# A change to a kernel

A Trainium2 kernel in raw Bass. Each change is traced through the code before it is run; then its result is given, and at the end why.

## The kernel

This version passes the check below. Parts that the changes do not touch are left out, as marked.

~~~python
from collections import deque
import numpy as np
import concourse.bass as bass
from concourse import mybir
# ... lines 5 to 11 stand in the diff
W2ROW = 2048 + 256 + 8
U = 128
EPS = 1e-5
# ... lines 15 to 17 left out
    def wait_ge(self, sem, n):
        if n > self.passed.get(id(sem), 0):
            self.passed[id(sem)] = n
            self.e.wait_ge(sem, n)
class Chain:
    def __init__(self, sem, w):
        self.sem, self.w, self.n = sem, w, 0
    def up(self):
        self.n += 1
        return 1
    def hold(self):
        self.w.wait_ge(self.sem, self.n)
class Arena:
    def __init__(self, nc, at):
        self.nc, self.at = nc, at
    def __call__(self, name, shape, dt):
        size = int(np.prod(shape[1:])) * 4
        t = self.nc.alloc_sbuf_tensor_at(name, shape, dt, offset=self.at)
        self.at += (size + 31) // 32 * 32
        return t
# ... lines 38 to 68 left out
def build(nc, A, OUT):
# ... lines 70 to 76 left out
    def sem(name):
        return nc.alloc_semaphore(name)
    base = nc.sbuf_base if isinstance(nc.sbuf_base, int) else nc.sbuf_base()
    keep = Arena(nc, (base + 31) // 32 * 32)
    PS = [nc.alloc_psum_tensor(f"ps{i}", [128, 512], fp32) for i in range(8)]
    xs = nc.dram_tensor("xs_scratch", (NTF * TF, 256), fp32).ap()
    ys = nc.dram_tensor("ys_scratch", (NTF * TF, 256), fp32).ap()
    qd = [nc.dram_tensor(f"q_scratch{i}", (2, 256, 256), fp32).ap() for i in range(2)]
# ... lines 85 to 91 stand in the diff
    iota256, mask2, erev = CST[:, 384:640], CST[:, 640:642], CST[:, 648:656]
    k256, tidx, pidx, tie = CST[:, 656:672], CST[:, 672:672 + NTF], CST[:, 712:713], CST[:, 720:976]
    gmask = CST[:, 713:717]
# ... lines 95 to 104 left out
    x_v = A["x"].rearrange("(t p) d -> p t d", p=128)
# ... lines 106 to 108 left out
    def flat(z):
        return z.rearrange("p a b -> p (a b)")
# ... lines 111 to 113 left out
    def stats_dve(e, w, k, t0, n, mv, r, src):
# ... lines 115 to 124 left out
        e.tensor_scalar(v, mv[:, t0:t0 + n, 1], EPS, None, ALU.add).then_inc(s_st, 1)
# ... lines 126 to 128 left out
        e.tensor_scalar(r.bitcast(i32), u.bitcast(i32), -1, 0x5f3759df, ALU.mult, ALU.add).then_inc(s_st, 1)
    def newton_pool(e, w, k, t0, n, r):
        v, u, r = LTMP[:, k % 2 * 2, 0:n], LTMP[:, k % 2 * 2 + 1, 0:n], r[:, t0:t0 + n]
        w.wait_ge(s_st, 5 * k + 5)
        for j in range(3):
            w.wait_ge(s_nw, 12 * k + 4 * j)
            e.tensor_tensor(u, r, r, ALU.mult).then_inc(s_nw, 1)
            w.wait_ge(s_nw, 12 * k + 4 * j + 1)
            e.tensor_tensor(u, u, v, ALU.mult).then_inc(s_nw, 1)
            w.wait_ge(s_nw, 12 * k + 4 * j + 2)
            e.tensor_scalar(u, u, -0.5, 1.5, ALU.mult, ALU.add).then_inc(s_nw, 1)
            w.wait_ge(s_nw, 12 * k + 4 * j + 3)
            e.tensor_tensor(r, r, u, ALU.mult).then_inc(s_nw, 1)
# ... lines 142 to 145 left out
    s_end = sem("phase_end")
    def phase_end(e, w, n):
        e.drain().then_inc(s_end, 1)
        w.wait_ge(s_end, 5 * n)
    class Attn:
# ... lines 151 to 162 left out
        def max_dve(self, e, w, u):
            for x in range(2):
# ... lines 165 to 167 left out
                e.tensor_reduce(self.NM[:, u % 4, 2 * x:2 * x + 2], PS[SB[n % 3]][:, :].rearrange("p (h j) -> p h j", h=2),
                                AX.X, ALU.max, negate=True).then_inc(self.s_mx, 1)
        def exp_act(self, e, w, u):
            for x in range(2):
# ... lines 172 to 175 left out
                for y in range(2):
                    c = 2 * x + y
                    i = e.activation(self.P[u % 4][:, c, :], PS[SB[n % 3]][:, y * 256:y * 256 + 256], ACT.Exp,
                                     bias=self.NM[:, u % 4, c:c + 1], accum_out=self.SM[:, u % 4, c:c + 1])
# ... lines 180 to 184 left out
        def norm_pool(self, e, w, u):
# ... lines 186 to 188 left out
            e.tensor_tensor(p, p, self.RS[:, u % 4, :].unsqueeze(2).to_broadcast([128, 4, 256]), ALU.mult).then_inc(self.s_pn, 1)
        def turn_pe(self, e, w, u):
            for h in range(2):
                w.wait_ge(self.s_pn, u + 1)
                w.wait_ge(self.s_tv, 2 * u + h - 1)
                for jt in range(2):
                    for lt in range(2):
                        c0 = jt * 256 + lt * 128
# ... lines 197 to 199 left out
        def turn_act(self, e, w, u, pv_before):
            for h in range(2):
                w.wait_ge(self.s_tr, 2 * u + h + 1)
                w.wait_ge(self.s_pv, pv_before)
                e.activation(self.PT[u % 4][h][:, :], PS[TB[h]][:, :], ACT.Copy).then_inc(self.s_tv, 1)
    mem = Arena(nc, base1)
# ... lines 206 to 227 left out
    mem_w = Arena(nc, base1 + WKV_AT - 16 * 1024)
    assert mem.at <= mem_w.at
    WS = mem_w("WS", [128, 2, 2048], fp32)
    W1K = [mem_w(f"W1K{i}", [128, 2, 2048], f32r) for i in range(2)]
# ... lines 232 to 238 stand in the diff
    d_cd = [sem(f"d_cd{i}") for i in range(2)]
    s_xn, s_xt, s_qm, s_q = sem("xn0"), sem("xnt0"), sem("qmm0"), sem("qhl0")
    s_cm, s_am, s_ix, s_oh, s_ohm, s_gm = (sem(n) for n in ("ckvmm", "argmm", "argix", "onehot", "onehotT", "memmm"))
# ... lines 242 to 259 left out
    def pe_l0(e, w):
        for s in seq0:
# ... lines 262 to 265 left out
            if step == "s":
# ... lines 267 to 270 left out
                _, ready, at = m0(("mk", b))
                w.wait_ge(ready, at + 1)
# ... lines 273 to 298 left out
            elif step == "q":
                _, ready, at = m0(("xt", b))
                w.wait_ge(d_w0_w1, 48)
                w.wait_ge(ready, at + 1)
# ... lines 303 to 316 left out
            elif step == "am":
                _, ready, at = m0(("q", b))
                w.wait_ge(ready, at + 1)
# ... lines 320 to 332 left out
            elif step == "mk":
                for of in ("oh", "kv"):
                    _, ready, at = m0((of, b))
                    w.wait_ge(ready, at + 1)
# ... lines 337 to 344 left out
            elif step == "o":
                w.wait_ge(a0.s_ot, 4 * b + 4)
                w.wait_ge(free, before)
                for lt in range(2):
                    for g in range(4):
                        i = e.matmul(M[:, lt * 256:lt * 256 + 256], OT[k][:, g, lt * 128:lt * 128 + 128], WC[:, g, :],
# ... lines 351 to 357 stand in the diff
            b, k = n, n % 2
            if step in ("xt", "q", "kv", "am", "oh", "mk", "o"):
# ... lines 360 to 370 left out
            elif step == "x":
                w.wait_ge(s_nw, newton_done(stat0["ln", b // 4]))
                w.wait_ge(s_xt, b)
                for lt in range(2):
                    i = normal(e, XN[:, lt, :], X[:, 2 * b + lt, :], 2 * b + lt, MV, RSTD)
# ... lines 376 to 382 stand in the diff
                w.wait_ge(s_qm, b)
                e.tensor_copy(flat(XNT[:, :, :]), M[:, :]).then_inc(free, 1)
            elif step == "q":
                w.wait_ge(s_qm, b + 1)
                w.wait_ge(s_am, b)
                e.tensor_scalar(flat(QT[:, :, :]), M[:, :], 0.25, None, ALU.mult).then_inc(free, 1)
                w.wait_ge(free, before + 1)
                w.wait_ge(d_qw, 32 * b)
                e.tensor_copy(flat(QH[:, :, :]), flat(QT[:, :, :])).then_inc(s_q, 1)
                w.wait_ge(s_q, 2 * b + 1)
                e.tensor_tensor(flat(QL[:, :, :]), flat(QT[:, :, :]), flat(QH[:, :, :]).bitcast(fp32), ALU.subtract).then_inc(s_q, 1)
            elif step == "kv":
                w.wait_ge(s_cm, b + 1)
                w.wait_ge(s_gm, b)
                e.tensor_copy(flat(CKV[:, :, :]), M[:, 0:288]).then_inc(free, 1)
# ... lines 398 to 413 left out
            elif step == "oh":
                w.wait_ge(s_ohm, b + 1)
                w.wait_ge(s_gm, b)
                e.tensor_copy(flat(OHT[:, :, :]), M[:, :]).then_inc(free, 1)
# ... lines 418 to 430 left out
            elif step == "o":
                w.wait_ge(s_wo, b + 1)
                xv = flat(X[:, 2 * b:2 * b + 2, :])
                e.tensor_tensor(xv, xv, M[:, :], ALU.add).then_inc(free, 1)
# ... lines 435 to 442 left out
    def pool_l0(e, w):
# ... lines 444 to 447 left out
        for step, n in seq0:
# ... lines 449 to 455 left out
            elif step == "kv":
                at = split_at[b]
                w.wait_ge(d_ct[k], 16 * (b // 2 + 1))
                w.wait_ge(d_cd[k], 32 * (b // 2))
                e.tensor_copy(CHL[k][0][:, :], flat(CT[k][:, :, :])).then_inc(s_spl, 1)
                w.wait_ge(s_spl, at + 1)
                e.tensor_tensor(CHL[k][1][:, :], flat(CT[k][:, :, :]), CHL[k][0][:, :].bitcast(fp32), ALU.subtract).then_inc(s_spl, 1)
                if 2 <= b < 10:
                    ws, hi, lo = (flat(z[:, :, :])[:, 512 * (b - 2):512 * (b - 1)] for z in (WS, *W1K))
                    w.wait_ge(d_ws_wr_wc1, 16)
                    e.tensor_copy(hi, ws).then_inc(s_spl, 1)
                    w.wait_ge(s_spl, at + 3)
# ... lines 468 to 474 stand in the diff
        for b in range(2):
            e.dma_start(CT[b][:, :, :], ctx_v[:, :, b * 256:b * 256 + 256]).then_inc(d_ct[b], 16)
        for step, n in seq0:
# ... lines 478 to 488 left out
            elif step == "kv":
                w.wait_ge(s_spl, split_at[b] + 2)
                for j in range(2):
                    e.dma_start(ctd[b, j], CHL[k][j][:, :].bitcast(fp32)).then_inc(d_cd[k], 16)
# ... lines 493 to 499 stand in the diff
                    w.wait_ge(d_zero, 16 * (b - 3))
                    e.dma_start(xs_z[:, m * (b - 3):m * (b - 2), :], ZERO[:, :].unsqueeze(1).to_broadcast([128, m, 256])).then_inc(d_zero, 16)
# ... lines 502 to 508 left out
    mem = Arena(nc, base1)
# ... lines 510 to 521 left out
    mem = Arena(nc, base1 + FFN_AT)
# ... lines 523 to 546 left out
    def kv_pe(e, w, b):
        w.wait_ge(d_kc[b % 3], 16 * (b // 3 + 1))
        c = [CHR[b % 3][:, j, :].rearrange("p (a b) -> p a b", a=2) for j in range(2)]
        for n in range(8):
# ... lines 551 to 553 left out
            if n < 4:
                for h in range(2):
                    c0 = (2 * n + h) * 128
# ... lines 557 to 560 left out
            else:
                jt, c0 = (n - 4) // 2, 1024 + n % 2 * 512
# ... lines 563 to 567 left out
    def pe_route(e, w):
# ... lines 569 to 590 left out
        e.matmul(PS[1][:, 0:256], ones, flat(v3("C")), start=True, stop=True).then_inc(s_cum, 1)
        for b in range(3, 16):
            kv_pe(e, w, b)
    def act_route(e, w):
        for b in range(16):
            w.wait_ge(s_rt, b + 1)
            w.wait_ge(s_rl, b - 1)
            e.activation(flat(XT2[b % 2][:, :, :]), PS[b % 2][:, :], ACT.Copy).then_inc(s_rx, 1)
        w.wait_ge(s_lg, 1)
        e.activation(flat(v3("E")), flat(v3("L")), ACT.Exp).then_inc(s_le, 1)
        for t in range(128):
            w.wait_ge(s_kvm, t + 1)
            w.wait_ge(d_ks[t // 2 % 4], 32 * (t // 8))
            e.activation(KVS[t % 8][:, :], PS[KVB[t % 5]][:, :], ACT.Copy).then_inc(s_kve, 1)
    def sp_route(e, w):
        e.dma_start(WR[:, :, :], A["wr0"]).then_inc(d_ws_wr_wc1, 16)
# ... lines 607 to 619 left out
    def dve_route(e, w):
# ... lines 621 to 627 left out
        e.tensor_copy(flat(v3("L")), PS[6][:, 0:256]).then_inc(s_chain, c.up())
        c.hold()
        e.tensor_reduce(r32["mx"][:, :], v3("L"), AX.X, ALU.max).then_inc(s_chain, c.up())
# ... lines 631 to 633 left out
        e.tensor_reduce(r32["s"][:, :], v3("E"), AX.X, ALU.add).then_inc(s_chain, c.up())
        c.hold()
        e.reciprocal(r32["s"][:, :], r32["s"][:, :]).then_inc(s_chain, c.up())
        c.hold()
        e.tensor_tensor(v3("P"), v3("E"), b8("s"), ALU.mult).then_inc(s_chain, c.up())
        for k, oh in ((0, "O1"), (1, "O2")):
            top = W12[:, k, :]
            c.hold()
            e.tensor_reduce(top, v3("P"), AX.X, ALU.max).then_inc(s_chain, c.up())
            c.hold()
            e.tensor_tensor(v3("EQ"), v3("P"), top.unsqueeze(2).to_broadcast([128, 32, 8]), ALU.is_equal).then_inc(s_chain, c.up())
            c.hold()
            e.tensor_tensor(v3("EQ"), v3("EQ"), over_t(erev), ALU.mult).then_inc(s_chain, c.up())
            c.hold()
            e.tensor_reduce(r32["i"][:, :], v3("EQ"), AX.X, ALU.max).then_inc(s_chain, c.up())
            c.hold()
            e.tensor_tensor(v3(oh), over_t(erev), b8("i"), ALU.is_equal).then_inc(s_chain, c.up())
# ... lines 651 to 656 left out
        e.tensor_copy(flat(v3("T")), PS[1][:, 0:256]).then_inc(s_chain, c.up())
# ... lines 658 to 725 left out
    mem = Arena(nc, base1)
    XR = [mem(f"XR{i}", [128, 2, 256], fp32) for i in range(3)]
    XRP = [[mem(f"XRP{i}{j}", [128, 512], f32r) for j in range(2)] for i in range(2)]
    HF = [mem(f"HF{i}", [128, 512], fp32) for i in range(2)]
    HP = [[mem(f"HP{i}{j}", [128, 8, 256], f32r) for j in range(2)] for i in range(2)]
# ... lines 731 to 738 left out
    def pe_ffn(e, w):
# ... lines 740 to 747 left out
        def up(i):
            for p in range(4):
                w.wait_ge(s_xrp, 2 * i + 2)
                w.wait_ge(s_w1l, 4 * i + 4)
                w.wait_ge(s_ge, 4 * i + p - 3)
                for hh in range(2):
                    hc = 2 * p + hh
                    for cc in range(2):
                        for n, (wi, xi) in enumerate(PAIRS):
                            m = e.matmul(PS[p][:, hh * 256:hh * 256 + 256],
                                         W1P[i % 2][wi][:, cc * 1024 + hc * 128:cc * 1024 + hc * 128 + 128],
                                         XRP[i % 2][xi][:, cc * 256:cc * 256 + 256],
                                         start=(cc == 0 and n == 0), stop=(cc == 1 and n == 2))
                m.then_inc(s_um, 1)
        def down(i):
            k = i % 2
            w.wait_ge(s_hp, 8 * i + 8)
            w.wait_ge(s_w2l, 4 * i + 4)
            w.wait_ge(s_ye, i - 1)
            for s in range(2):
                for hc in range(8):
                    for n, (hi, wi) in enumerate(PAIRS):
                        m = e.matmul(PS[4 + k][:, s * 256:s * 256 + 256], HP[k][hi][:, hc, s * 128:s * 128 + 128],
                                     W2P[k][wi][:, hc * 256:hc * 256 + 256],
                                     start=(hc == 0 and n == 0), stop=(hc == 7 and n == 2))
            m.then_inc(s_ym, 1)
# ... lines 774 to 781 left out
    def act_ffn(e, w):
# ... lines 783 to 789 left out
        for i in range(NTF):
            for p in range(4):
# ... lines 792 to 794 left out
                for hh in range(2):
                    hc = 2 * p + hh
                    m = e.activation(HF[p % 2][:, hh * 256:hh * 256 + 256], PS[p][:, hh * 256:hh * 256 + 256], ACT.Gelu,
                                     bias=WE2[i % 2][:, 2304 + hc:2305 + hc])
# ... lines 799 to 807 left out
    def dve_ffn(e, w):
        def turn(i):
            hi, lo = XRP[i % 2]
# ... lines 811 to 816 left out
        for i in range(-1, NTF):
            j = i + 1
            if j < NTF:
                for p in range(4):
                    n = 4 * j + p
                    hi, lo = (flat(z[:, 2 * p:2 * p + 2, :]) for z in HP[j % 2])
# ... lines 823 to 877 left out
    mem = Arena(nc, base1)
# ... lines 879 to 890 left out
    WT = [mem(f"WT{i}", [128, 2048], fp32) for i in range(2)]
    mem.at = attn_at
# ... lines 893 to 922 left out
    def pe_l1(e, w):
        for s in seq1:
# ... lines 925 to 927 left out
            if step == "s":
                b, p = n // 8, n % 8
                _, ready, at = m1(("q", b, p // 2))
# ... lines 931 to 960 left out
            elif step == "q":
# ... lines 962 to 964 left out
                for j in range(2):
                    c0 = (2 * s[2] + j) * 128
# ... lines 967 to 981 left out
    def dve_l1(e, w):
        def c_add(b):
            for j, n in enumerate((0, 2, 1, 3)):
# ... lines 985 to 988 left out
                e.scalar_tensor_tensor(X[:, t, :], GY[n][:, :], W12[:, k, t:t + 1], X[:, t, :], ALU.mult, ALU.add).then_inc(s_ca, 1)
# ... lines 990 to 1001 left out
        for i in range(2):
            for n in range(2):
                scale = 1.0 if i else 0.125
                ws, hi, lo = (z[:, 1024 * n:1024 * n + 1024] for z in (WT[i], *(flat(z[:, :, :]) for z in (W1O if i else W1Q))))
                w.wait_ge(s_wh, 2 * i + n + 1)
                e.scalar_tensor_tensor(lo, ws, scale, hi.bitcast(fp32), ALU.mult, ALU.subtract).then_inc(s_wl, 1)
        for s in seq1:
# ... lines 1009 to 1015 left out
            elif step == "pv":
                hi, lo = (z[:, n % 8, :] for z in OT1[n // 8 % 2])
                w.wait_ge(a1.s_pv, n + 1)
                w.wait_ge(s_om, 2 * (n // 8 - 1))
                e.tensor_copy(hi, PS[OB][:, 0:256]).then_inc(a1.s_ot, 1)
                w.wait_ge(a1.s_ot, 2 * n + 1)
                e.tensor_tensor(lo, PS[OB][:, 0:256], hi.bitcast(fp32), ALU.subtract).then_inc(a1.s_ot, 1)
# ... lines 1023 to 1026 left out
            elif step == "p1":
                w.wait_ge(s_nw, newton_done(stat1["m", n]))
                w.wait_ge(s_xs, n)
                for lt in range(2):
                    t = 2 * n + lt
                    normal(e, XN1[:, lt, :], X[:, t, :], t, MV, RSTD).then_inc(s_xn1, 1)
                    w.wait_ge(s_xn1, 4 * n + 2 * lt + 1)
                    normal(e, XN1[:, lt, :], XN1[:, lt, :], t, MV2, RSTD2).then_inc(s_xn1, 1)
            elif step == "p1b":
# ... lines 1036 to 1043 left out
                e.tensor_copy(flat(XNP[0][:, :, :]), flat(XN1[:, :, :])).then_inc(s_xh, 1)
            elif step == "q":
                hi, lo = (flat(z[:, 2 * s[2]:2 * s[2] + 2, :]) for z in Q1)
                w.wait_ge(s_qh, 4 * n + s[2] + 1)
                e.tensor_tensor(lo, M[:, :], hi.bitcast(fp32), ALU.subtract).then_inc(free, 1)
            elif step == "o":
# ... lines 1050 to 1054 left out
                e.tensor_tensor(TMP1[:, 0:256], M[:, 0:256], BO[:, :], ALU.add).then_inc(free, 1)
                w.wait_ge(free, before + 1)
                w.wait_ge(s_tanh, 1)
                e.scalar_tensor_tensor(xv, TMP1[:, 0:256], TG[:, 1:2], xv, ALU.mult, ALU.add).then_inc(s_xa, 1)
# ... lines 1059 to 1061 left out
    def act_l1(e, w):
        for i in range(2):
            w.wait_ge(d_wt[i], 16)
            for n in range(2):
                hi = flat((W1O if i else W1Q)[0][:, :, :])[:, 1024 * n:1024 * n + 1024]
                e.activation(hi, WT[i][:, 1024 * n:1024 * n + 1024], ACT.Copy, scale=1.0 if i else 0.125).then_inc(s_wh, 1)
        w.wait_ge(d_w0_w1, 96)
        e.activation(TG[:, 1:2], TG[:, 0:1], ACT.Tanh).then_inc(s_tanh, 1)
        for s in seq1:
# ... lines 1071 to 1075 left out
            elif step == "q":
                M, _, _ = m1(s)
                w.wait_ge(s_qm1, 4 * n + s[2] + 1)
                w.wait_ge(a1.s_sc, keys_read(n, s[2]))
                e.activation(flat(Q1[0][:, 2 * s[2]:2 * s[2] + 2, :]), M[:, :], ACT.Copy).then_inc(s_qh, 1)
            elif step == "kk":
                w.wait_ge(d_kl, 16 * (n + 1))
                w.wait_ge(a1.s_sc, keys_read(n, s[2]))
                e.activation(flat(K1[0][:, 2 * s[2]:2 * s[2] + 2, :]), KS[:, 512 * s[2]:512 * s[2] + 512], ACT.Copy).then_inc(s_kh, 1)
    def pool_l1(e, w):
# ... lines 1086 to 1095 left out
        for s in seq1:
# ... lines 1097 to 1111 left out
            elif step == "kk":
                hi, lo = (flat(z[:, 2 * s[2]:2 * s[2] + 2, :]) for z in K1)
                w.wait_ge(s_kh, 4 * n + s[2] + 1)
                e.tensor_tensor(lo, KS[:, 512 * s[2]:512 * s[2] + 512], hi.bitcast(fp32), ALU.subtract).then_inc(s_kl, 1)
    def sp_l1(e, w):
        e.dma_start(GB[:, :, :], A["gb"]).then_inc(d_w0_w1, 16)
        e.dma_start(BO[:, :], A["bo"].to_broadcast([128, 256])).then_inc(d_w0_w1, 16)
        e.dma_start(TG[:, 0:1], A["gate"].to_broadcast([128, 1])).then_inc(d_w0_w1, 16)
        e.dma_start(KS[:, :], kd[0]).then_inc(d_kl, 16)
        for i in range(2):
            e.dma_start(WT[i][:, :].rearrange("p (a b) -> p a b", a=2 + 6 * i), A["w1o" if i else "w1q"]).then_inc(d_wt[i], 16)
        for s in seq1:
# ... lines 1124 to 1127 left out
            elif step == "v":
                w.wait_ge(s_wl, 4)
                w.wait_ge(a1.s_pv, 8 * (n - 1))
# ... lines 1131 to 1166 stand in the diff
                w.wait_ge(s_pm, 3 * b + 3)
                for lt in range(2):
                    m = e.transpose(PS[2 + b % 2][:, 256 + lt * 128:384 + lt * 128],
                                    PMT[:, b * 256 + lt * 128:b * 256 + lt * 128 + 128], ident)
                m.then_inc(s_pt3, 1)
            b = n - 1
            if 0 <= b < 16:
                w.wait_ge(d_ws_wr_wc1, 64)
                w.wait_ge(s_x3e, b + 1)
                w.wait_ge(s_pb, b - 1)
# ... lines 1177 to 1180 left out
            if b < 16:
                w.wait_ge(s_x3, b + 1)
                w.wait_ge(s_x3e, b - 1)
                for cc in range(2):
                    for lt in range(2):
                        m = e.transpose(PS[b % 2][:, cc * 256 + lt * 128:cc * 256 + lt * 128 + 128],
                                        X3[b % 2][:, lt, cc * 128:cc * 128 + 128], ident)
                m.then_inc(s_x3t, 1)
            b = n - 3
# ... lines 1190 to 1218 stand in the diff
                w.wait_ge(s_nw, newton_done(stat1["o", b]))
                w.wait_ge(s_x3t, b - 1)
                w.wait_ge(s_x3p, 2 * (b - 1))
                for lt in range(2):
                    i = normal(e, X3[b % 2][:, lt, :], X[:, 2 * b + lt, :], 2 * b + lt, MV, RSTD)
                i.then_inc(s_x3, 1)
# ... lines 1225 to 1236 stand in the diff
                pv = PMT[:, b * 256:b * 256 + 256].rearrange("p (n t) -> p n t", t=32)
                c.hold()
                w.wait_ge(d_ws_wr_wc1, 64)
                w.wait_ge(s_lg3, b + 1)
                e.scalar_tensor_tensor(LT3[:, :], PS[2 + b % 2][:, 0:256], BC1[:, :], tie, ALU.add, ALU.add).then_inc(s_pm, c.up())
                c.hold()
                e.tensor_reduce(GM3[:, :], lv, AX.X, ALU.max).then_inc(s_pm, c.up())
# ... lines 1244 to 1252 stand in the diff
                w.wait_ge(s_x3t, b + 1)
                w.wait_ge(s_lg3, b - 1)
                e.activation(flat(X3T[b % 2][:, :, :]), PS[b % 2][:, :], ACT.Copy).then_inc(s_x3e, 1)
# ... lines 1256 to 1352 stand in the diff
        @block.tensor
        def _(e):
            w = Waits(e)
            pe_l0(e, w)
            phase_end(e, w, 1)
            pe_route(e, w)
            phase_end(e, w, 2)
            pe_ffn(e, w)
            phase_end(e, w, 3)
# ... lines 1362 to 1369 stand in the diff
            dve_l0(e, w)
            phase_end(e, w, 1)
            dve_route(e, w)
            phase_end(e, w, 2)
            dve_ffn(e, w)
            phase_end(e, w, 3)
# ... lines 1376 to 1383 stand in the diff
            act_l0(e, w)
            phase_end(e, w, 1)
            act_route(e, w)
            phase_end(e, w, 2)
            act_ffn(e, w)
            phase_end(e, w, 3)
# ... lines 1390 to 1397 stand in the diff
            pool_l0(e, w)
            phase_end(e, w, 1)
            pool_route(e, w)
            phase_end(e, w, 2)
            pool_ffn(e, w)
            phase_end(e, w, 3)
# ... lines 1404 to 1410 stand in the diff
            sp_l0(e, w)
            phase_end(e, w, 1)
            sp_route(e, w)
            phase_end(e, w, 2)
            sp_ffn(e, w)
            phase_end(e, w, 3)
# ... lines 1417 to 1424 stand in the diff
    c[:, 0:128] = np.eye(128)
    c[:, 128:256] = p[:, None] < p[None, :]
    c[:, 256:384] = 1.0
    c[:, 384:640] = np.arange(256)
    c[:, 640:642] = p[:, None] % 32 // 16 == np.arange(2)
    c[:, 648:656] = 8 - np.arange(8)
    c[:, 656:672] = TF * np.arange(16)
    c[:, 672:672 + NTF] = np.arange(NTF)
    c[:, 712] = p
    c[:, 713:717] = p[:, None] // 32 == np.arange(4)
    c[:, 720:976] = np.tile(np.linspace(0.0, 1e-6, 32, dtype=np.float32), 8)
    return c
def layout(i):
    def half(w):
        return np.ascontiguousarray(w.reshape(2, 128, -1).transpose(1, 0, 2))
# ... lines 1440 to 1448 left out
    return {
# ... lines 1450 to 1452 left out
        "wq0": half(f["L0_xattn_Wq"].T),
        "wkv0": half(np.concatenate([np.tile(kv[:, 0:16], (1, 8)), kv[:, 16:32]], axis=1)),
        "wc0": wc0,
        "wr0": half(f["L0_ffn_Wr"].T),
        "we1": np.ascontiguousarray(f["L0_ffn_W1"].reshape(8, 2, 128, 1024).transpose(0, 2, 1, 3)).reshape(1024, 2048),
        "we2": we2.reshape(1024, W2ROW),
        "w1q": half(f["L1_xattn_w_q"]),
        "w1kv": half(f["L1_xattn_w_kv"]),
        "w1o": np.ascontiguousarray(f["L1_xattn_w_out"].reshape(8, 128, 256).transpose(1, 0, 2)),
        "gb": np.ascontiguousarray(np.stack([f["L1_xattn_ln_gamma"].reshape(2, 128).T,
# ... lines 1463 to 1473 stand in the diff
    import concourse.bacc as bacc
    from concourse.bass_utils import run_bass_kernel_spmd
    nc = bacc.Bacc("TRN2", target_bir_lowering=False, num_devices=1)
    arrays = layout(inputs)
    aps = {n: nc.dram_tensor("in_" + n, a.shape, mybir.dt.from_np(a.dtype), kind="ExternalInput").ap()
           for n, a in arrays.items()}
    out = nc.dram_tensor("out", (4096, 256), mybir.dt.float32, kind="ExternalOutput").ap()
    build(nc, aps, out)
    r = run_bass_kernel_spmd(nc, [{"in_" + n: a for n, a in arrays.items()}], core_ids=[0])
    return r.results[0]["out"].reshape(16, 256, 256)
~~~

## The check

Each version is built for the chip and then run in the instruction-level simulator with its race detector on. The run must end, and the outputs must be finite and agree with the reference within bounds. A version can fail by a data race, a semaphore race, a deadlock, NaN or inf, wrong values, a read of memory that it has not written, or a refusal by the build. The simulator fills memory that was never written with NaN and refuses most reads of bytes that still belong to an earlier tile.

## Change 1, to the kernel above

~~~diff
--- before.py
+++ after.py
@@ -5,7 +5,6 @@
 NCONST = 976
 TF = 256
 NTF = 39
-NR = 6
 FFN_AT = 60 * 1024
 KV_AT = 95 * 1024
 WKV_AT = 123 * 1024
@@ -85,7 +84,7 @@
     ctd = nc.dram_tensor("ctx_scratch", (16, 2, 128, 512), fp32).ap()
     kd = nc.dram_tensor("k_scratch", (16, 128, 2048), fp32).ap()
     vd = nc.dram_tensor("v_scratch", (16, 128, 2048), fp32).ap()
-    rpd = nc.dram_tensor("rp_scratch", (128, 128, 256), fp32).ap()
+    rpd = nc.dram_tensor("rp_scratch", (64, 4, 32, 256), fp32).ap()
     X = keep("X", [128, 32, 256], fp32)
     CST = keep("CST", [128, NCONST], fp32)
     ident, ustrict, ones = CST[:, 0:128], CST[:, 128:256], CST[:, 256:384]
@@ -232,7 +231,7 @@
     ctx_v = A["ctxT"].rearrange("(c p) n -> p c n", c=2)
     xs_z = xs.rearrange("(n p) d -> p n d", p=128)
     d_cst, d_w0_w1, d_ws_wr_wc1, d_zero = sem("d_cst"), sem("d_w0_w1"), sem("d_ws_wr_wc1"), sem("d_zero")
-    d_x_wf2 = [sem(f"d_x_wf2{i}") for i in range(4)]
+    d_x_wf1 = [sem(f"d_x_wf1{i}") for i in range(4)]
     d_ct = [sem(f"d_ct{i}") for i in range(2)]
     d_qw = sem("d_qw")
     d_qs = [sem(f"d_qs{i}") for i in range(2)]
@@ -351,7 +350,7 @@
                                      start=(g == 0), stop=(g == 3))
                 i.then_inc(s_wo, 1)
     def dve_l0(e, w):
-        w.wait_ge(d_x_wf2[0], 16)
+        w.wait_ge(d_x_wf1[0], 16)
         stats_dve(e, w, 0, 0, 8, MV, RSTD, lambda t: X[:, t, :])
         for s in seq0:
             step, n = s
@@ -376,7 +375,7 @@
                 i.then_inc(s_xn, 1)
                 if b % 4 == 2 and b < 12:
                     c = b // 4 + 1
-                    w.wait_ge(d_x_wf2[c], 16)
+                    w.wait_ge(d_x_wf1[c], 16)
                     stats_dve(e, w, stat0["ln", c], 8 * c, 8, MV, RSTD, lambda t: X[:, t, :])
             elif step == "xt":
                 w.wait_ge(s_xt, b + 1)
@@ -468,7 +467,7 @@
                     e.tensor_tensor(lo, ws, hi.bitcast(fp32), ALU.subtract).then_inc(s_spl, 1)
     def sp_l0(e, w):
         e.dma_start(CST[:, :], A["cst"]).then_inc(d_cst, 16)
-        e.dma_start(X[:, 0:8, :], x_v[:, 0:8, :]).then_inc(d_x_wf2[0], 16)
+        e.dma_start(X[:, 0:8, :], x_v[:, 0:8, :]).then_inc(d_x_wf1[0], 16)
         e.dma_start(WQ[:, :, :], A["wq0"]).then_inc(d_w0_w1, 16)
         e.dma_start(WKV[:, :, :], A["wkv0"]).then_inc(d_w0_w1, 16)
         e.dma_start(WC[:, :, :], A["wc0"]).then_inc(d_w0_w1, 16)
@@ -493,7 +492,7 @@
                 if b == 1:
                     e.dma_start(WS[:, :, :], A["w1kv"]).then_inc(d_ws_wr_wc1, 16)
                 if b < 3:
-                    e.dma_start(X[:, 8 * b + 8:8 * b + 16, :], x_v[:, 8 * b + 8:8 * b + 16, :]).then_inc(d_x_wf2[b + 1], 16)
+                    e.dma_start(X[:, 8 * b + 8:8 * b + 16, :], x_v[:, 8 * b + 8:8 * b + 16, :]).then_inc(d_x_wf1[b + 1], 16)
                 else:
                     m = NTF * TF // 128 // 13
                     w.wait_ge(s_ms, 1)
@@ -1131,36 +1130,75 @@
                 e.dma_start(flat(V1[n % 2][:, :, :]), vd[n]).then_inc(d_vl[n % 2], 16)
     mem = Arena(nc, base1)
     PMT = mem("PMT", [128, 4096], fp32)
-    INT = mem("INT", [128, 32, 128], fp32)
     B2 = mem("B2", [128, 256], fp32)
-    mem_b = Arena(nc, mem.at)
     WC1 = mem("WC1", [128, 2, 128], fp32)
     BC1 = mem("BC1", [128, 1], fp32)
     B1 = mem("B1", [128, 32], fp32)
-    WF1 = mem("WF1", [128, 2, 128, 32], fp32)
+    GM3 = mem("GM3", [128, 8], fp32)
+    INT = mem("INT", [128, 32, 64], fp32)
+    WF2 = [mem(f"WF2{i}", [128, 8, 256], fp32) for i in range(2)]
+    RP = [mem(f"RP{i}", [128, 2, 4, 256], fp32) for i in range(2)]
+    px_at = mem.at
     PX = mem("PX", [128, 2, 128, 64], fp32)
+    wf1_at = mem.at
+    WF1 = [mem(f"WF1{i}", [128, 2, 8, 4, 32], fp32) for i in range(2)]
     X3 = [mem(f"X3{i}", [128, 2, 256], fp32) for i in range(2)]
-    X3P = [[mem(f"X3P{i}{j}", [128, 2, 256], f32r) for j in range(2)] for i in range(4)]
+    X3P = [[mem(f"X3P{i}{j}", [128, 2, 256], f32r) for j in range(2)] for i in range(3)]
     X3T = [mem(f"X3T{i}", [128, 2, 256], fp32) for i in range(2)]
     LT3 = mem("LT3", [128, 256], fp32)
-    GM3 = mem("GM3", [128, 8], fp32)
-    PB3 = [mem(f"PB3{i}", [128, 2, 512], f32r) for i in range(2)]
+    PBT = [mem(f"PBT{i}", [128, 2, 128], f32r) for i in range(2)]
     RL = mem("RL", [128, 8, 64], fp32)
-    d_wf1 = sem("d_wf1")
+    R2B = Arena(nc, px_at)("R2B", [128, 64, 256], fp32)
+    mem = Arena(nc, wf1_at)
+    R2 = [mem(f"R2{i}", [128, 8, 256], fp32) for i in range(4)]
+    XO = [mem(f"XO{i}", [128, 2, 256], fp32) for i in range(4)]
+    d_wf1, d_wf2 = d_x_wf1[0:2], d_x_wf1[2:4]
+    d_b1 = sem("d_b1")
+    d_rp = [sem(f"d_rp{i}") for i in range(2)]
+    d_r2 = [sem(f"d_r2{i}") for i in range(4)]
+    d_out = [sem(f"d_out{i}") for i in range(4)]
     s_x3, s_x3p, s_x3t, s_x3e, s_lg3 = sem("x3"), sem("x3split"), sem("x3T"), sem("x3evict"), sem("logits3")
-    s_pm, s_pt3, s_pb, s_ga, s_px = sem("perm"), sem("permT"), sem("permblk"), sem("gathermm"), sem("px")
-    s_u3, s_in = sem("upmm3"), sem("inner3")
+    s_pm, s_pt3, s_pb, s_ga, s_px = sem("perm"), sem("permT"), sem("permtok"), sem("gathermm"), sem("px")
+    s_u3, s_in, s_dm, s_ed, s_ea, s_rm, s_xo = (sem(n) for n in (
+        "upmm3", "inner3", "downmm3", "rp_dve", "rp_act", "returnmm", "xout"))
+    DVE_BANKS = (3, 2)
+    def rp_done(w, hf, g, r):
+        nd = DVE_BANKS[hf]
+        if r < nd:
+            w.wait_ge(s_ed, (0, 24)[hf] + nd * g + r + 1)
+        else:
+            w.wait_ge(s_ea, (0, 8)[hf] + (4 - nd) * g + r - nd + 1)
     def pe_perm(e, w):
         def up(hf):
-            w.wait_ge(d_wf1, 48)
             w.wait_ge(s_px, 32 * (hf + 1))
-            for q8 in range(4):
-                for q in range(8 * q8, 8 * q8 + 8):
+            for c in range(4):
+                w.wait_ge(d_wf1[c % 2], 16 + 16 * (2 * hf + c // 2 + 1))
+                if hf:
+                    rp_done(w, 0, 7, c)
+                for q in range(8):
                     for cc in range(2):
                         for r in range(4):
-                            m = e.matmul(PS[4 + q8][32 * r:32 * r + 32, (q % 8) * 64:(q % 8) * 64 + 64],
-                                         WF1[:, cc, 4 * q + r, :], PX[:, cc, 4 * q + r, :], start=(cc == 0), stop=(cc == 1))
+                            m = e.matmul(PS[4 + c][32 * r:32 * r + 32, q * 64:q * 64 + 64],
+                                         WF1[c % 2][:, cc, q, r, :], PX[:, cc, 32 * r + 8 * c + q, :],
+                                         start=(cc == 0), stop=(cc == 1))
                 m.then_inc(s_u3, 1)
+        def down(hf, g):
+            c = g // 2
+            w.wait_ge(s_in, 8 * hf + 8)
+            w.wait_ge(d_wf2[c % 2], 16 + 16 * (2 * hf + c // 2 + 1))
+            for r in range(4):
+                if hf == 0:
+                    w.wait_ge(s_px, 4 * (8 + g) + r + 1)
+                elif g:
+                    rp_done(w, 1, g - 1, r)
+            for jj in range(2):
+                for par in range(2):
+                    q = 4 * g + 2 * jj + par
+                    for r in range(4):
+                        m = e.matmul(PS[4 + r][64 * par:64 * par + 64, 256 * jj:256 * jj + 256],
+                                     INT[32 * r:32 * r + 32, q, :], WF2[c % 2][32 * r:32 * r + 32, q % 8, :],
+                                     start=True, stop=True)
+            m.then_inc(s_dm, 1)
         for n in range(19):
             b = n - 2
             if 0 <= b < 16:
@@ -1190,29 +1228,70 @@
             if b >= 0:
                 w.wait_ge(s_pb, b + 1)
                 w.wait_ge(s_x3p, 2 * b + 2)
+                for k in range(4):
+                    w.wait_ge(s_px, 4 * b + k - 3)
+                    if b == 8:
+                        w.wait_ge(s_in, 2 * k + 1)
+                    elif b > 8:
+                        rp_done(w, 0, b - 9, k)
                 for lt in range(2):
                     for cc in range(2):
-                        k = 2 * lt + cc
-                        w.wait_ge(s_px, 4 * b + k - 3)
-                        w.wait_ge(s_in, 2 * k + 1 if b >= 8 else 0)
                         for i in range(2):
-                            m = e.matmul(PS[4 + k][:, :], X3P[b % 4][i][:, lt, cc * 128:cc * 128 + 128], PB3[b % 2][:, lt, :],
-                                         start=(i == 0), stop=(i == 1))
-                        m.then_inc(s_ga, 1)
+                            for k in range(4):
+                                c0 = (2 * lt + cc) * 128
+                                m = e.matmul(PS[4 + k][:, c0:c0 + 128], X3P[b % 3][i][32 * k:32 * k + 32, lt, cc * 128:cc * 128 + 128],
+                                             PBT[b % 2][32 * k:32 * k + 32, lt, :], start=(i == 0), stop=(i == 1))
+                m.then_inc(s_ga, 1)
+                if b >= 8:
+                    down(0, b - 8)
                 if b % 8 == 7:
                     up(b // 8)
+        for g in range(8):
+            down(1, g)
+        def bias(b):
+            w.wait_ge(d_b1, 32)
+            w.wait_ge(s_xo, b - 7)
+            if b < 8 and b >= 4:
+                rp_done(w, 1, 7, b - 4)
+            for lt in range(2):
+                e.matmul(PS[b % 8][:, lt * 256:lt * 256 + 256], PMT[:, b * 256 + lt * 128:b * 256 + lt * 128 + 128], B2[:, :],
+                         start=True, stop=True, skip_group_check=True)
+        for hf in range(2):
+            for b in range(8 * hf, 8 * hf + 8):
+                bias(b)
+            for b in range(8 * hf, 8 * hf + 8):
+                if hf:
+                    w.wait_ge(d_rp[0], rp_sent(14))
+                    w.wait_ge(d_rp[1], rp_sent(15))
+                else:
+                    w.wait_ge(d_r2[b % 4], 16 * (b // 4 + 1))
+                for lt in range(2):
+                    for n in range(4):
+                        tok = b * 256 + lt * 128 + 32 * n
+                        m = e.matmul(PS[b % 8][32 * n:32 * n + 32, lt * 256:lt * 256 + 256], PMT[:, tok:tok + 32],
+                                     R2B[:, (b - 8) * 8 + 4 * lt + n, :] if hf else R2[b % 4][:, 4 * lt + n, :],
+                                     start=False, stop=True, skip_group_check=True)
+                m.then_inc(s_rm, 1)
     def dve_perm(e, w):
         c = Chain(s_pm, w)
         ci = Chain(s_in, w)
         def up(hf):
             for q8 in range(4):
                 ci.hold()
-                w.wait_ge(d_wf1, 48)
+                w.wait_ge(d_b1, 32)
                 w.wait_ge(s_u3, 4 * hf + q8 + 1)
                 e.tensor_tensor(RL[:, :, :], PS[4 + q8][:, :].rearrange("p (q n) -> p q n", q=8),
                                 B1[:, 8 * q8:8 * q8 + 8].unsqueeze(2).to_broadcast([128, 8, 64]), ALU.add).then_inc(s_in, ci.up())
                 ci.hold()
-                e.tensor_scalar(INT[:, 8 * q8:8 * q8 + 8, hf * 64:hf * 64 + 64], RL[:, :, :], 0.0, None, ALU.max).then_inc(s_in, ci.up())
+                w.wait_ge(s_dm, 8 * hf)
+                e.tensor_scalar(INT[:, 8 * q8:8 * q8 + 8, :], RL[:, :, :], 0.0, None, ALU.max).then_inc(s_in, ci.up())
+        def down(hf, g):
+            n = 8 * hf + g
+            w.wait_ge(s_dm, n + 1)
+            if n >= 2:
+                w.wait_ge(d_rp[n % 2], rp_sent(n - 2))
+            for r in range(DVE_BANKS[hf]):
+                e.tensor_copy(RP[n % 2][:, :, r, :], PS[4 + r][:, :].rearrange("p (j d) -> p j d", j=2)).then_inc(s_ed, 1)
         for n in range(19):
             b = n
             if b < 16:
@@ -1225,12 +1304,8 @@
             b = n - 2
             if 0 <= b < 16:
                 w.wait_ge(s_pt3, b + 1)
-                w.wait_ge(s_ga, 4 * (b - 1))
-                for lt in range(2):
-                    i = e.tensor_tensor(PB3[b % 2][:, lt, :].rearrange("p (g s) -> p g s", g=4),
-                                        PS[2 + b % 2][:, 256 + lt * 128:384 + lt * 128].unsqueeze(1).to_broadcast([128, 4, 128]),
-                                        gmask.unsqueeze(2).to_broadcast([128, 4, 128]), ALU.mult)
-                i.then_inc(s_pb, 1)
+                w.wait_ge(s_ga, b - 1)
+                e.tensor_copy(flat(PBT[b % 2][:, :, :]), PS[2 + b % 2][:, 256:512]).then_inc(s_pb, 1)
             b = n - 1
             if 0 <= b < 16:
                 lv = LT3[:, :].rearrange("p (n t) -> p n t", t=32)
@@ -1244,9 +1319,31 @@
                 c.hold()
                 e.tensor_tensor(pv, lv, GM3[:, :].unsqueeze(2).to_broadcast([128, 8, 32]), ALU.is_equal).then_inc(s_pm, c.up())
             b = n - 3
+            if b >= 8:
+                down(0, b - 8)
             if b >= 0 and b % 8 == 7:
                 up(b // 8)
+        for g in range(8):
+            down(1, g)
+        for b in range(16):
+            w.wait_ge(s_rm, b + 1)
+            w.wait_ge(d_out[b % 4], 16 * (b // 4))
+            e.tensor_tensor(flat(XO[b % 4][:, :, :]), flat(X[:, 2 * b:2 * b + 2, :]), PS[b % 8][:, :], ALU.add).then_inc(s_xo, 1)
+    def rp_sent(n):
+        k = n // 2 + 1
+        return 16 * (4 * min(k, 4) + 16 * max(k - 4, 0))
     def act_perm(e, w):
+        def down(hf, g):
+            n = 8 * hf + g
+            w.wait_ge(s_dm, n + 1)
+            if n >= 2:
+                w.wait_ge(d_rp[n % 2], rp_sent(n - 2))
+            for r in range(DVE_BANKS[hf], 4):
+                e.activation(RP[n % 2][:, :, r, :], PS[4 + r][:, :].rearrange("p (j d) -> p j d", j=2), ACT.Copy).then_inc(s_ea, 1)
+        def r_load(b):
+            w.wait_ge(s_rm, b - 3)
+            for r in range(4):
+                e.dma_start(R2[b % 4][32 * r:32 * r + 32, :, :], rpd[8 * b:8 * b + 8, r].rearrange("n q d -> q n d")).then_inc(d_r2[b % 4], 16)
         for n in range(19):
             b = n
             if b < 16:
@@ -1256,97 +1353,71 @@
             b = n - 3
             if b >= 0:
                 for k in range(4):
-                    lt, cc = k // 2, k % 2
-                    n0 = (8 * b + 4 * lt) % 64
-                    w.wait_ge(s_ga, 4 * b + k + 1)
+                    n0 = 8 * b % 64 + k
+                    w.wait_ge(s_ga, b + 1)
                     w.wait_ge(s_u3, 4 * (b // 8))
-                    e.activation(PX[:, cc, :, n0:n0 + 4].rearrange("p s n -> p n s"),
-                                 PS[4 + k][:, :].rearrange("p (n s) -> p n s", n=4), ACT.Copy).then_inc(s_px, 1)
+                    for lt in range(2):
+                        m = e.activation(PX[:, :, :, n0 + 4 * lt], PS[4 + k][:, 256 * lt:256 * lt + 256].rearrange("p (c s) -> p c s", c=2), ACT.Copy)
+                    m.then_inc(s_px, 1)
+                if b >= 8:
+                    down(0, b - 8)
+        for i in range(2):
+            w.wait_ge(d_rp[i], rp_sent(6 + i))
+        w.wait_ge(s_u3, 8)
+        w.wait_ge(s_in, 16)
+        for b in range(4):
+            r_load(b)
+        for g in range(8):
+            down(1, g)
+        for b in range(4, 8):
+            r_load(b)
     def pool_perm(e, w):
         for b in range(16):
-            x, hi, lo = (flat(z[:, :, :]) for z in (X3[b % 2], *X3P[b % 4]))
+            x, hi, lo = (flat(z[:, :, :]) for z in (X3[b % 2], *X3P[b % 3]))
             w.wait_ge(s_x3, b + 1)
-            w.wait_ge(s_ga, 4 * (b - 3))
+            w.wait_ge(s_ga, b - 2)
             e.tensor_copy(hi, x).then_inc(s_x3p, 1)
             w.wait_ge(s_x3p, 2 * b + 1)
             e.tensor_tensor(lo, x, hi.bitcast(fp32), ALU.subtract).then_inc(s_x3p, 1)
     def sp_perm(e, w):
+        def load_wf1(m):
+            w.wait_ge(s_u3, m - 1)
+            e.dma_start(WF1[m % 2][:, :, :, :, :], A["wf1"][m % 4]).then_inc(d_wf1[m % 2], 16)
+        def load_wf2(m):
+            w.wait_ge(s_dm, 2 * (m - 1))
+            e.dma_start(WF2[m % 2][:, :, :], A["wf2"][:, 8 * (m % 4):8 * (m % 4) + 8, :]).then_inc(d_wf2[m % 2], 16)
         e.dma_start(WC1[:, :, :], A["wc1"]).then_inc(d_ws_wr_wc1, 16)
         e.dma_start(BC1[:, :], A["bc1"]).then_inc(d_ws_wr_wc1, 16)
-        e.dma_start(B1[:, :], A["b1_1"]).then_inc(d_wf1, 16)
-        e.dma_start(B2[:, :], A["b2_1"]).then_inc(d_wf1, 16)
-        e.dma_start(WF1[:, :, :, :], A["wf1"]).then_inc(d_wf1, 16)
-    mem = mem_b
-    WF2 = mem("WF2", [128, 32, 256], fp32)
-    IM = [mem(f"IM{i}", [128, 4, 128], fp32) for i in range(2)]
-    RP = [mem(f"RP{i}", [128, 1024], fp32) for i in range(4)]
-    R2 = [mem(f"R2{i}", [128, 8, 256], fp32) for i in range(NR)]
-    XO = [mem(f"XO{i}", [128, 2, 256], fp32) for i in range(4)]
-    d_rp = [sem(f"d_rp{i}") for i in range(4)]
-    d_r2 = [sem(f"d_r2{i}") for i in range(NR)]
-    d_out = [sem(f"d_out{i}") for i in range(4)]
-    s_im, s_fm, s_e0, s_e1, s_cm2, s_xo = (sem(n) for n in ("innermask", "downmm3", "rp0", "rp1", "returnmm", "xout"))
-    def pe_down(e, w):
-        for q in range(32):
-            k = q % 2
-            w.wait_ge(s_im, q + 1)
-            w.wait_ge(d_x_wf2[q // 8], 32)
-            for p in range(2):
-                w.wait_ge((s_e0, s_e1)[p], q - 1)
-                for j in range(2):
-                    m = e.matmul(PS[2 * k + p][:, j * 256:j * 256 + 256], IM[k][:, 2 * p + j, :], WF2[:, q, :], start=True, stop=True)
-                m.then_inc(s_fm, 1)
-        w.wait_ge(d_wf1, 48)
-        w.wait_ge(s_e0, 32)
-        w.wait_ge(s_e1, 32)
-        for b in range(16):
-            w.wait_ge(d_r2[b % NR], 16 * (b // NR + 1))
-            w.wait_ge(s_xo, b - 7)
-            for lt in range(2):
-                c0 = lt * 256
-                e.matmul(PS[b % 8][:, c0:c0 + 256], PMT[:, b * 256 + lt * 128:b * 256 + lt * 128 + 128], B2[:, :],
-                         start=True, stop=True, skip_group_check=True)
-                for n in range(4):
-                    tok = b * 256 + lt * 128 + 32 * n
-                    m = e.matmul(PS[b % 8][32 * n:32 * n + 32, c0:c0 + 256], PMT[:, tok:tok + 32], R2[b % NR][:, 4 * lt + n, :],
-                                 start=False, stop=True, skip_group_check=True)
-            m.then_inc(s_cm2, 1)
-    def dve_down(e, w):
-        def inner(q):
-            if q < 32:
-                w.wait_ge(s_fm, 2 * (q - 1))
-                e.tensor_tensor(IM[q % 2][:, :, :], INT[:, q, :].unsqueeze(1).to_broadcast([128, 4, 128]),
-                                gmask.unsqueeze(2).to_broadcast([128, 4, 128]), ALU.mult).then_inc(s_im, 1)
-        inner(0)
-        for q in range(32):
-            inner(q + 1)
-            w.wait_ge(s_fm, 2 * q + 1)
-            w.wait_ge(d_rp[q % 4], 16 * (q // 4))
-            e.tensor_copy(RP[q % 4][:, 0:512], PS[2 * (q % 2)][:, :]).then_inc(s_e0, 1)
-        for b in range(16):
-            w.wait_ge(s_cm2, b + 1)
-            w.wait_ge(d_out[b % 4], 16 * (b // 4))
-            e.tensor_tensor(flat(XO[b % 4][:, :, :]), flat(X[:, 2 * b:2 * b + 2, :]), PS[b % 8][:, :], ALU.add).then_inc(s_xo, 1)
-    def act_down(e, w):
-        for q in range(32):
-            w.wait_ge(s_fm, 2 * q + 2)
-            w.wait_ge(d_rp[q % 4], 16 * (q // 4))
-            e.activation(RP[q % 4][:, 512:1024], PS[2 * (q % 2) + 1][:, :], ACT.Copy).then_inc(s_e1, 1)
+        e.dma_start(B1[:, :], A["b1_1"]).then_inc(d_b1, 16)
+        e.dma_start(B2[:, :], A["b2_1"]).then_inc(d_b1, 16)
+        for m in range(2):
+            load_wf1(m)
+            load_wf2(m)
+        for m in range(2, 6):
+            load_wf1(m)
+        for g in range(8):
+            for r in range(4):
+                rp_done(w, 0, g, r)
+            for par in range(2):
+                for jj in range(2):
+                    e.dma_start(rpd[:, :, 4 * g + 2 * jj + par, :], RP[g % 2][64 * par:64 * par + 64, jj, :, :]).then_inc(d_rp[g % 2], 16)
+            if g % 2:
+                load_wf2(2 + g // 2)
+        for m in range(6, 8):
+            load_wf1(m)
+        for g in range(8):
+            for r in range(4):
+                rp_done(w, 1, g, r)
+            for r in range(4):
+                for par in range(2):
+                    for jj in range(2):
+                        p = 32 * r + 4 * g + 2 * jj + par
+                        e.dma_start(R2B[p:p + 1, :, :].rearrange("o n d -> n (o d)"), RP[g % 2][64 * par:64 * par + 64, jj, r, :]).then_inc(d_rp[g % 2], 16)
+            if g in (1, 3):
+                load_wf2(6 + g // 2)
         for b in range(16):
             w.wait_ge(s_xo, b + 1)
             e.dma_start(o_v[:, 2 * b:2 * b + 2, :], XO[b % 4][:, :, :]).then_inc(d_out[b % 4], 16)
-    def sp_down(e, w):
-        for j in range(4):
-            e.dma_start(WF2[:, 8 * j:8 * j + 8, :], A["wf2"][:, 8 * j:8 * j + 8, :]).then_inc(d_x_wf2[j], 16)
-        for q in range(32):
-            w.wait_ge(s_e0, q + 1)
-            w.wait_ge(s_e1, q + 1)
-            e.dma_start(rpd[:, 4 * q:4 * q + 4, :], RP[q % 4][:, :].rearrange("p (s d) -> p s d", s=4)).then_inc(d_rp[q % 4], 16)
-        for j in range(4):
-            w.wait_ge(d_rp[j], 16 * 8)
-        for b in range(16):
-            w.wait_ge(s_cm2, b - NR + 1)
-            e.dma_start(R2[b % NR][:, :, :], rpd[8 * b:8 * b + 8, :, :].rearrange("n s d -> s n d")).then_inc(d_r2[b % NR], 16)
         for j in range(4):
             w.wait_ge(d_out[j], 16 * 4)
     with nc.Block() as block:
@@ -1362,8 +1433,6 @@
             pe_l1(e, w)
             phase_end(e, w, 4)
             pe_perm(e, w)
-            phase_end(e, w, 5)
-            pe_down(e, w)
         @block.vector
         def _(e):
             w = Waits(e)
@@ -1376,8 +1445,6 @@
             dve_l1(e, w)
             phase_end(e, w, 4)
             dve_perm(e, w)
-            phase_end(e, w, 5)
-            dve_down(e, w)
         @block.scalar
         def _(e):
             w = Waits(e)
@@ -1390,8 +1457,6 @@
             act_l1(e, w)
             phase_end(e, w, 4)
             act_perm(e, w)
-            phase_end(e, w, 5)
-            act_down(e, w)
         @block.gpsimd
         def _(e):
             w = Waits(e)
@@ -1404,7 +1469,6 @@
             pool_l1(e, w)
             phase_end(e, w, 4)
             pool_perm(e, w)
-            phase_end(e, w, 5)
         @block.sync
         def _(e):
             w = Waits(e)
@@ -1417,8 +1481,6 @@
             sp_l1(e, w)
             phase_end(e, w, 4)
             sp_perm(e, w)
-            phase_end(e, w, 5)
-            sp_down(e, w)
 def constants():
     c = np.zeros((128, NCONST), np.float32)
     p = np.arange(128)
@@ -1463,11 +1525,11 @@
                                              f["L1_xattn_ln_beta"].reshape(2, 128).T], axis=1)),
         "bo": f["L1_xattn_b_out"].reshape(1, 256),
         "gate": f["L1_xattn_gate"].reshape(1, 1),
-        "wc1": half(f["L1_ffn_Wc"].reshape(256, 128)),
-        "bc1": f["L1_ffn_bc"].reshape(128, 1),
+        "wc1": half(f["L1_ffn_Wc"].reshape(256, 32, 4).transpose(0, 2, 1).reshape(256, 128)),
+        "bc1": np.ascontiguousarray(f["L1_ffn_bc"].T).reshape(128, 1),
         "b1_1": np.ascontiguousarray(f["L1_ffn_b1"].reshape(32, 4, 32).transpose(1, 2, 0).reshape(128, 32)),
-        "b2_1": f["L1_ffn_b2"].reshape(128, 256),
-        "wf1": np.ascontiguousarray(f["L1_ffn_W1"].reshape(128, 2, 128, 32).transpose(2, 1, 0, 3)),
+        "b2_1": np.ascontiguousarray(f["L1_ffn_b2"].transpose(1, 0, 2)).reshape(128, 256),
+        "wf1": np.ascontiguousarray(f["L1_ffn_W1"].reshape(4, 8, 4, 2, 128, 32).transpose(0, 4, 3, 1, 2, 5)),
         "wf2": np.ascontiguousarray(f["L1_ffn_W2"].reshape(32, 4, 256, 32).transpose(1, 3, 0, 2).reshape(128, 32, 256)),
     }
 def kernel(**inputs):
~~~

### Trace

1. The diff in order.
 - NR goes. `rpd` becomes (64, 4, 32, 256).
 - `d_x_wf2` is renamed `d_x_wf1`; its four semaphores now serve WF1 (0:2) and WF2 (2:4).
 - Arena: INT halves; WF1, WF2 and RP are double-buffered; PBT replaces PB3; X3P has three slots. R2B lies over PX. R2 and XO lie over WF1 and what follows.
 - `pe_perm`: up by quarter, gather by row tile, `down(hf, g)` on banks 4-7, then bias and return matmuls on banks 0-7.
 - `dve_perm`, `act_perm`, `pool_perm`, `sp_perm`: matching evictions, `r_load`, streaming loads, output.
 - The down phase and `phase_end(e, w, 5)` go.
 - `layout`: slots reordered to 32*r + q.

2. Renamed semaphores. Layer 0 adds 16 to each of `d_x_wf1[0..3]`. WF1 load m uses slot m%2, and PE waits `16 + 16 * (2 * hf + c // 2 + 1)`. For m=0 that is 32, for m=5 (hf=1, c=1) 64, for m=7 80. `load_wf1` waits `s_u3 >= m-1`, which says that use m-2 is finished. WF2 waits `s_dm >= 2*(m-1)`, and m-2 ends at exactly that count. Both streams agree.

3. Slot layout. `wf1` transposes to (c, p, cc, q, r, i), so slot 4*(8c+q)+r pairs with PX column `32 * r + 8 * c + q`. `wc1`, `bc1` and `b2_1` are permuted to r*32+q in the same way. In `down`, partition 32r+i of INT and WF2 matches, with q = 4g+2jj+par and WF2 block g//2. The values correspond.

4. Gather. For b=0 and k=0..3, row tile k writes only bank 4+k, so the TensorE rule against different row tiles in one bank is kept. The wait `s_px >= 4*b+k-3` covers eviction of b-1. At b=8, `s_in >= 2*k+1` covers the RL read; at b=9, `rp_done(w, 0, 0, k)` covers `down(0,0)`. PBT waits `s_ga >= b-1` (two slots) and X3P waits `s_ga >= b-2` (three slots). These close.

5. `down` and RP. `rp_done` gives hf0 three DVE banks (24 counts) and one ACT bank (8 counts); hf1 starts at 24 and 8. `rp_sent(6)` = 256 = four uses of four DMAs; `rp_sent(14)` = 1280. SP issues use n only after both engines have evicted it, and each waited for n-2, so every `d_rp` wait is for a complete total.

6. Deadlock? At n=11 PE runs gather 8, waiting for `s_in`, which DVE raises in `up(0)` at n=10. Then `down(0,0)` needs ACT's PX eviction of b=8, issued at n=11. DVE's `down(0,0)` needs only `s_dm >= 1`. No cycle appears. `bias(8)` needs `s_xo >= 1`, which follows return b=0.

7. Space and overlays. New totals: PMT 16 KiB, B2 and WC1 2, INT 8, WF2 16, RP 16, PX 64, R2+XO 40: about 162 KiB, against about 165 before. R2B is 64 KiB over PX's 64 KiB, and is written only after `rp_done(1, ...)`, hence after `up(1)`. R2[0..1] cover WF1 and R2[2..3] cover X3 and X3P; ACT waits `s_u3 >= 8` and `s_in >= 16` first, which puts the loads after every reader there.

8. `r_load` against its reader. ACT runs
 `for r in range(4): e.dma_start(R2[b % 4][32 * r:32 * r + 32, ...]).then_inc(d_r2[b % 4], 16)`.
 Each load therefore adds 64: after b=0 the count is 64, after b=4 it is 128. PE waits `w.wait_ge(d_r2[b % 4], 16 * (b // 4 + 1))`: 16 for b=0..3 and 32 for b=4..7. Does another line order the remaining three DMAs before PE? ACT queues no wait on `d_r2`; SP and DVE do not mention it. PE's other waits on this path are `d_b1`, `s_xo` and `rp_done(1, 7, ...)`, and an ACT eviction following an issue does not say the DMA has landed.
 The value 16 can be reached by increments of any of the four unordered DMAs. The Trainium skill's page on DMA states that two DMAs in flight on one semaphore can fill each other's count, and that completion is not FIFO per issuing engine. So this wait names no particular transfer.

9. Second round. At b=4 PE waits for 32, already exceeded by the first round's 64. `r_load(4)` is released by `s_rm >= 1` and refills R2[0]; PE's b=4 return matmuls read R2[0] with nothing ordering them after that refill. That is also an unordered read and write of R2[0], on every schedule.

10. Bias ordering in PSUM. `bias(b)` issues lt=0 then lt=1, both `start=True`, into the one bank `PS[b % 8]`. By the Trainium skill's page on PSUM, a start clears written bits over the whole 2 KiB bank in the quadrants it writes. The lt=1 start thus clears lt=0's bits, and the later `start=False` return matmul on columns 0:256 overwrites instead of adding. The B2 term is lost for the first 128 tokens of each block. The earlier code interleaved bias and return per lt, so it was not exposed. Whether it exceeds the bounds depends on the size of b2, which is not printed, and it would show only at comparison.

11. Remaining places. `DVE` output waits `d_out[b % 4] >= 16*(b//4)`, one DMA per use. R2B is read after `rp_sent(14)` and `rp_sent(15)`, complete totals. Both hold.

12. Ranking. The `d_r2` wait at b=0 is reached first: 16 awaited, four concurrent DMAs of 16 each on that semaphore. The ambiguous wait comes before the matmul whose read of R2 is unordered, so a semaphore race is the likeliest first report, with a data race on R2 close behind and the lost bias as a later wrong value. The forecast is failure.

Verdict before the run: it fails with a semaphore race (chance of passing: 4 in 100).

### Result

The version was refused by the build.

~~~text
AssertionError: Cannot rearrange SBTensorHandle or PSumTensorHandle across different partitions
  line 1543, in kernel: build(nc, aps, out)
  line 1472, in build: @block.sync
  line 1483, in _: sp_perm(e, w)
  line 1415, in sp_perm: e.dma_start(R2B[p:p + 1, :, :].rearrange("o n d -> n (o d)"), RP[g % 2][64 * par:64 * par + 64, jj, r, :]).then_inc(d_rp[g % 2], 16)
~~~

## Trying a fix

The build refuses the `R2B[p:p + 1, :, :].rearrange("o n d -> n (o d)")` that change 1 put into `sp_perm`. R2B is an SBUF tensor; its partition dim `o` would be merged with `d`, and `n`, a run inside one partition, would become the leading dim. The source has 64 partitions of 256 values, the destination one partition of 64 * 256. A repair has to move tokens from partitions into a row. Unsqueezing the source instead would put its partitions in a later dim, which a DMA mis-addresses. The printed first half already does the move through `rpd`, so the second half can use 64 further DRAM rows, then four loads into R2B after all stores. Two faults from steps 8 to 10 lie behind the refusal: `d_r2` gets 64 per load, not 16, and the second bias start clears the first half's bits.

~~~diff
--- before.py
+++ after.py
@@ -85,5 +85,5 @@
     kd = nc.dram_tensor("k_scratch", (16, 128, 2048), fp32).ap()
     vd = nc.dram_tensor("v_scratch", (16, 128, 2048), fp32).ap()
-    rpd = nc.dram_tensor("rp_scratch", (64, 4, 32, 256), fp32).ap()
+    rpd = nc.dram_tensor("rp_scratch", (128, 4, 32, 256), fp32).ap()
     X = keep("X", [128, 32, 256], fp32)
     CST = keep("CST", [128, NCONST], fp32)
@@ -1154,5 +1154,5 @@
     XO = [mem(f"XO{i}", [128, 2, 256], fp32) for i in range(4)]
     d_wf1, d_wf2 = d_x_wf1[0:2], d_x_wf1[2:4]
-    d_b1 = sem("d_b1")
+    d_b1, d_r2b = sem("d_b1"), sem("d_r2b")
     d_rp = [sem(f"d_rp{i}") for i in range(2)]
     d_r2 = [sem(f"d_r2{i}") for i in range(4)]
@@ -1249,22 +1249,22 @@
         for g in range(8):
             down(1, g)
-        def bias(b):
+        def bias(b, lt):
             w.wait_ge(d_b1, 32)
             w.wait_ge(s_xo, b - 7)
             if b < 8 and b >= 4:
                 rp_done(w, 1, 7, b - 4)
-            for lt in range(2):
-                e.matmul(PS[b % 8][:, lt * 256:lt * 256 + 256], PMT[:, b * 256 + lt * 128:b * 256 + lt * 128 + 128], B2[:, :],
-                         start=True, stop=True, skip_group_check=True)
+            e.matmul(PS[b % 8][:, lt * 256:lt * 256 + 256], PMT[:, b * 256 + lt * 128:b * 256 + lt * 128 + 128], B2[:, :],
+                     start=True, stop=True, skip_group_check=True)
         for hf in range(2):
             for b in range(8 * hf, 8 * hf + 8):
-                bias(b)
+                bias(b, 0)
             for b in range(8 * hf, 8 * hf + 8):
                 if hf:
-                    w.wait_ge(d_rp[0], rp_sent(14))
-                    w.wait_ge(d_rp[1], rp_sent(15))
+                    w.wait_ge(d_r2b, 64)
                 else:
-                    w.wait_ge(d_r2[b % 4], 16 * (b // 4 + 1))
+                    w.wait_ge(d_r2[b % 4], 64 * (b // 4 + 1))
                 for lt in range(2):
+                    if lt:
+                        bias(b, 1)
                     for n in range(4):
                         tok = b * 256 + lt * 128 + 32 * n
@@ -1331,6 +1331,5 @@
             e.tensor_tensor(flat(XO[b % 4][:, :, :]), flat(X[:, 2 * b:2 * b + 2, :]), PS[b % 8][:, :], ALU.add).then_inc(s_xo, 1)
     def rp_sent(n):
-        k = n // 2 + 1
-        return 16 * (4 * min(k, 4) + 16 * max(k - 4, 0))
+        return 64 * (n // 2 + 1)
     def act_perm(e, w):
         def down(hf, g):
@@ -1401,5 +1400,5 @@
             for par in range(2):
                 for jj in range(2):
-                    e.dma_start(rpd[:, :, 4 * g + 2 * jj + par, :], RP[g % 2][64 * par:64 * par + 64, jj, :, :]).then_inc(d_rp[g % 2], 16)
+                    e.dma_start(rpd[0:64, :, 4 * g + 2 * jj + par, :], RP[g % 2][64 * par:64 * par + 64, jj, :, :]).then_inc(d_rp[g % 2], 16)
             if g % 2:
                 load_wf2(2 + g // 2)
@@ -1409,11 +1408,13 @@
             for r in range(4):
                 rp_done(w, 1, g, r)
-            for r in range(4):
-                for par in range(2):
-                    for jj in range(2):
-                        p = 32 * r + 4 * g + 2 * jj + par
-                        e.dma_start(R2B[p:p + 1, :, :].rearrange("o n d -> n (o d)"), RP[g % 2][64 * par:64 * par + 64, jj, r, :]).then_inc(d_rp[g % 2], 16)
+            for par in range(2):
+                for jj in range(2):
+                    e.dma_start(rpd[64:128, :, 4 * g + 2 * jj + par, :], RP[g % 2][64 * par:64 * par + 64, jj, :, :]).then_inc(d_rp[g % 2], 16)
             if g in (1, 3):
                 load_wf2(6 + g // 2)
+        w.wait_ge(d_rp[0], rp_sent(14))
+        w.wait_ge(d_rp[1], rp_sent(15))
+        for r in range(4):
+            e.dma_start(R2B[32 * r:32 * r + 32, :, :], rpd[64:128, r].rearrange("n q d -> q n d")).then_inc(d_r2b, 16)
         for b in range(16):
             w.wait_ge(s_xo, b + 1)
~~~

No SBUF partition dim is merged any more. Every RP use sends four DMAs, so `rp_sent` is 64 per use; `d_r2` counts 64 per load and `d_r2b` 64 in all. The second half's DRAM rows are disjoint from those ACT still reads. Each bias start now precedes only its own half's returns. One semaphore is added against several removed, and no SBUF. The unproved parts are the 32-row tiles and the reads beside left-out lines, never run before. Chance of passing: 72 in 100.

The patched version passed the check.

The run confirms that the refusal is gone and the whole patched version passes; it was not run on a chip. It tested neither the `d_r2` nor the bias hunk alone. The patch cures the fault for the check, but gives up the direct SBUF copies into R2B, half the early bias, and each row's copy as its `g` finishes. "Each bias start now precedes only its own half's returns" is false: `bias(b, 0)` precedes both halves' returns.

## Why change 1 failed

The rule that decides the case is in the message itself: a rearrange of a raw SBUF tensor (an `SBTensorHandle`, as the message puts it) may not carry its partition axis among the others, and here a size of 1 did not exempt that axis. Before the change, `RP[q % 4][:, :].rearrange("p (s d) -> p s d", s=4)` kept `p` alone in front, and the R2 loads reordered only the DRAM side, where no axis is a partition.

On a chip. The build refuses this version, so no program exists and nothing reaches a chip.

The trace in hindsight. Step 5 counted the `d_rp` increments of these DMAs, and steps 7 and 11 discussed when R2B is written and read, but none looked at the destination expression. Its legality was assumed, although the declaration `("R2B", [128, 64, 256], fp32)` shows which axis is the partition.

Step 12 ranked run-time faults first, although a refusal by the build precedes any run. The verdict was right that the version fails and wrong about how.

The faults of steps 8 to 10 were read from the printed lines, and no run showed them. The patched version waits for `64 * (b // 4 + 1)`, which also closes step 9, and it issues the second bias start after the first half's returns. Step 9 holds as a statement about synchronization: no wait covers the refill on any schedule, though in a particular run it may happen to land before the read.

To carry over. When a change reshapes an on-chip tensor with `rearrange`, in a DMA or in any other instruction, check first that the partition axis stays alone in front, even for a slice of one partition; only then count semaphores.
